# A change to a kernel

A Trainium2 kernel in raw Bass. Each change is traced through the code before it is run; then its result is given, and at the end why.

## The inputs

From the reference program:

~~~python
kernel_name = 'mk_flamingo_gated_d2_seqx_r8_74a391'
~~~

The reference program's inputs, by name, type and shape:

~~~text
x: float32 [8, 128, 128]
ctx_1024: float32 [8, 120, 128]
g_xattn: float32 [2]
g_ffn: float32 [2]
L0_xattn_ln_gamma: float32 [128]
L0_xattn_ln_beta: float32 [128]
L0_xattn_w_q: float32 [128, 1024]
L0_xattn_w_kv: float32 [128, 2048]
L0_xattn_w_out: float32 [1024, 128]
L0_xattn_b_out: float32 [128]
L0_xattn_gate: float32 [1]
L0_ffn_gate_w: float32 [128, 8]
L0_ffn_gate_b: float32 [8]
L0_ffn_w1: float32 [8, 128, 256]
L0_ffn_b1: float32 [8, 256]
L0_ffn_w2: float32 [8, 256, 128]
L0_ffn_b2: float32 [8, 128]
L1_xattn_Wq: float32 [128, 128]
L1_xattn_bq: float32 [128]
L1_xattn_Wk: float32 [128, 128]
L1_xattn_bk: float32 [128]
L1_xattn_Wv: float32 [128, 128]
L1_xattn_bv: float32 [128]
L1_ffn_Wr1: float32 [128, 32]
L1_ffn_br1: float32 [32]
L1_ffn_Wr2: float32 [32, 8]
L1_ffn_br2: float32 [8]
L1_ffn_Ws1: float32 [128, 512]
L1_ffn_bs1: float32 [512]
L1_ffn_Ws2: float32 [512, 128]
L1_ffn_bs2: float32 [128]
L1_ffn_We1: float32 [8, 128, 512]
L1_ffn_be1: float32 [8, 512]
L1_ffn_We2: float32 [8, 512, 128]
L1_ffn_be2: float32 [8, 128]
~~~

## The kernel

This version passes the check below. Parts that the changes do not touch are left out, as marked.

~~~python
import concourse.bass as bass
from concourse import mybir
from contextlib import ExitStack
F32 = mybir.dt.float32
F32R = mybir.dt.float32r
BF16 = mybir.dt.bfloat16
I32 = mybir.dt.int32
U32 = mybir.dt.uint32
ALU = mybir.AluOpType
ACT = mybir.ActivationFunctionType
AX = mybir.AxisListType.X
BANKS = 8
EPS = 1e-5
def flamingo_kernel(nc: bass.Bass, t, out: bass.AP):
    B, TOK, C = t["x"].shape
    SK = t["ctx_1024"].shape[1]
    INNER = t["L0_xattn_w_q"].shape[1]
    DH = 64
    H = INNER // DH
    CH = INNER // 128
    N = B * TOK
    HALF = N // 2
    HB = B // 2
    KHALF = HB * SK
    SCALE0 = float(DH) ** -0.5
    SCALE1 = float(C) ** -0.5
    E = t["L0_ffn_w1"].shape[0]
    HID0 = t["L0_ffn_w1"].shape[2]
    HC0 = HID0 // 128
    HID1 = t["L1_ffn_We1"].shape[2]
    HC1 = HID1 // 128
    R1 = t["L1_ffn_Wr1"].shape[1]
    HG = 4
    GROUPS = H // HG
    STEPS = B * GROUPS
    TILES = 2 * HALF // 128 + E - 1
    TG = 4
    TGROUPS = -(-TILES // TG)
    SLOTS = TILES * 128
    PAGES = HALF // 128
    RING = 3
    CW = C + 2
    FREE = 1 + 2 * HALF
    def group_tiles(g):
        return range(TG * g, min(TG * (g + 1), TILES))
    LT, LPV, LY = 3, 4, 7
    X0, X0N = "x", "x normed"
    schedule = []
    def expert_units(p):
        return [(1, p, e) for e in range(E)]
    def route_items(n, p):
        return [("logits", n, p), ("top", n, p), ("hot", n, p), ("weights", n, p), ("wT", n, p), ("b2", n, p)]
    def tile_items(lag=2):
        for j in range(TILES + lag):
            if j < TILES:
                if j % TG == TG - 2 and j // TG + 1 < TGROUPS:
                    schedule.append(("gT", j // TG + 1))
                schedule.append(("upt", j))
            if j >= lag:
                schedule.append(("dnt", j - lag))
    def norm_items(n, p):
        return [("stats", n, p), ("xhat", n, p), ("xT", n, p)]
    AHEAD = 7
# ... lines 64 to 66 left out
    unit_at = {unit: u for u, unit in enumerate(units)}
    chunks_of = {1: HC0, 3: HC1}
    def add_units(mine, between):
        rest = list(between)
        def some():
            if rest:
                schedule.extend(rest.pop(0))
        for n, p, e in mine:
            u = unit_at[(n, p, e)]
            schedule.extend(("up", n, p, e, c) for c in range(chunks_of[n]))
            some()
            if u:
                schedule.append(("down", *units[u - 1]))
            some()
        return rest
    def parts_of(unit):
        return [("part", *unit, i) for i in range(HB)]
    def add_second_units(mine, between, last, into_last):
        rest = list(between)
        summed = []
        def some():
            if rest:
                schedule.extend(rest.pop(0))
        for unit in mine:
            schedule.extend(("up", *unit, c) for c in range(0, HC1 // 2))
            if last is not None and last[0] == 1:
                schedule.append(("down", *last))
                last = None
            schedule.extend(summed)
            some()
            schedule.extend(("up", *unit, c) for c in range(HC1 // 2, HC1))
            some()
            if last is not None:
                schedule.extend(parts_of(last)[0:HB // 2])
                some()
                schedule.extend(parts_of(last)[HB // 2:])
                some()
                summed = [("down", *last)]
            last = unit
        schedule.extend(parts_of(last)[0:HB // 2])
        schedule.extend(summed)
        schedule.extend(into_last)
        schedule.extend(parts_of(last)[HB // 2:])
        schedule.append(("down", *last))
        return rest
    def one_by_one(items):
        return [[item] for item in items]
    schedule += [("ctxT", 0), ("split", "w_v", 0), ("split", "w_v", 1), ("ctxT", 1)]
    schedule += [("v0", 0, 0), ("v0", 0, 1), ("stats", X0, 0), ("v0", 1, 0), ("v0", 1, 1)]
    schedule += [("split", "w_k", 0), ("xhat", X0, 0), ("stats", X0, 1), ("v0", 2, 0), ("v0", 2, 1)]
    schedule += [("stats", X0N, 0), ("split", "w_k", 1), ("xhat", X0, 1), ("v0", 3, 0), ("v0", 3, 1)]
    schedule += [("cols",), ("xhat", X0N, 0), ("stats", X0N, 1), ("v0", 4, 0), ("v0", 4, 1)]
    schedule += [("split", "w_q", 0), ("xhat", X0N, 1), ("split", "w_q", 1)]
    schedule += [("v0", b, p) for b in range(5, B) for p in range(2)]
    for c in range(CH):
        schedule += [("k0", c, p) for p in range(2)]
        schedule += {3: [("xT", 0, 0)], 4: [("xT", 0, 1)], 7: [("xbias", 0)]}.get(c, [])
    schedule += [("q0", c, 0) for c in range(CH)]
    for c in range(CH):
        schedule += [("attend", c), ("q0", c, 1)]
        if c >= 4 and c % 2 == 0:
            schedule.append(("split", "w1", (c - 4) // 2))
    first_done = HB * GROUPS - 1 + LY + 1
    early = first_done - 5
    ahead = {early: ("stats", 1, (0, HB // 2)), early + 1: ("xhat", 1, (0, HB // 2))}
    spaced = dict(zip((0, 1, 4, 7, 8, 9, 10, 12), [("stats", 1, (HB // 2, HB)), ("xhat", 1, (HB // 2, HB)),
                                                   ("xT", 1, 0), *route_items(1, 0)[:-1]]))
    tail = expert_units(0)[:3]
    for i in range(CH, STEPS + LY):
        schedule.append(("attend", i))
        if 4 <= i < 4 + 2 * E and i % 2 == 0:
            schedule.append(("split", "w1", (i - 4) // 2))
        if i in ahead:
            schedule.append(ahead[i])
        if i - first_done in spaced:
            schedule.append(spaced[i - first_done])
        if i in (STEPS, STEPS + 2, STEPS + 4):
            add_units([tail.pop(0)], [])
    n_tail = 3 - len(tail)
    def with_gaps(items, after):
        return [part for item in items for part in ([[item], []] if item[0] in after else [[item]])]
    attend1 = {p: with_gaps(norm_items(2, p) + [("q1", p), ("s1", p), ("s1exp", p), ("pT1", p), ("o1", p)], ("xhat",))
               for p in range(2)}
    into_ff1 = [[("stats", 3, 0)], [("xhat", 3, 0)], [], [], [("xT", 3, 0)], [("r1", 0)],
                [("xbias", 3, 0), ("logits", 3, 0), ("lexp", 3, 0)]]
    splits = [("split", "we1", i) for i in range(E + 1)]
    rest = add_units(expert_units(0)[n_tail:], [[("stats", 1, 1), ("b2", 1, 0)]] + one_by_one(
        [("xhat", 1, 1), ("k1", 0), ("xT", 1, 1), ("logits", 1, 1), ("top", 1, 1), ("v1", 0),
         ("hot", 1, 1), ("weights", 1, 1), ("k1", 1), ("v1", 1), ("wT", 1, 1), ("b2", 1, 1)]))
    chain = [[]] + attend1[0] + into_ff1
    chain = [(rest[k] if k < len(rest) else []) + items for k, items in enumerate(chain)]
    chain = [splits[k:k + 1] + items for k, items in enumerate(chain)]
    chain[0] = [("consts",)] + chain[0]
    rest = add_units(expert_units(1), chain)
    scatters = [("scatter", i) for i in range(HB)]
    rest = [[("stats", 2, 1)], sum(rest, []), [("xhat", 2, 1)], [("xT", 2, 1)], [("q1", 1)],
            [("s1", 1), ("s1exp", 1)], [("top", 3, 0), ("tau", 0)], [("hot", 3, 0), ("weights", 3, 0)], [("pT1", 1)],
            [("wT", 3, 0), ("o1", 1), ("stats", 3, 1)],
            [], [("xhat", 3, 1), ("b2", 3, 0)], [("xT", 3, 1)], [("r1", 1)],
            [("logits", 3, 1), ("lexp", 3, 1), ("xbias", 3, 1)], [("top", 3, 1), ("hot", 3, 1)], [],
            [("rank",), *scatters],
            [("tiles",)], [("pages",)], [("tau", 1)], [("weights", 3, 1)],
            [("wT", 3, 1), ("bias",)], [("b2", 3, 1)]]
    rest = add_second_units(ahead_of_tiles, rest, units[unit_at[ahead_of_tiles[0]] - 1], [("gT", 0)])
    for items in rest:
        schedule.extend(items)
    tile_items()
    add_second_units(behind_tiles, [], None, [])
    schedule.insert(-1, ("comb",))
    def by_scalar(item):
        return item[0] == "v0" or item[2] == 1 or (item[0] == "q0" and item[1] % 2 == 1)
    def part_key(item):
        _, n, p, e, i = item
        return ("down2" if (n, p, e) == units[-1] and i >= HB // 2 else "down", n, p, e)
    fill_at = {}
    fills_of_bank = [0] * BANKS
    def plan(key, bank):
        fill_at[key] = (bank, fills_of_bank[bank])
        fills_of_bank[bank] += 1
    FILLS = ("ctxT", "cols", "v0", "k0", "xT", "q0", "logits", "wT", "b2", "k1", "v1", "q1", "s1", "pT1", "o1",
             "r1", "up", "rank", "bias", "gT", "upt")
    S0_BANKS = (0, 1, 5, 7)
    turn = downs = 0
    step = -1
    for item in schedule:
        if item[0] in FILLS and 0 <= step < STEPS + LY - 1:
            spare = (4, 6) if item[0] == "q0" else (0, 1) if item[0] == "up" else (6,)
            plan(item, spare[turn % len(spare)])
            turn += 1
        elif item[0] in FILLS:
            plan(item, turn % 6)
            turn += 1
        elif item[0] == "dnt" or (item[0] == "down" and item[1] == 1):
            plan(item, 6 + downs % 2)
            downs += 1
        elif item[0] == "part" and (item[4] == 0 or item[1:] == (*units[-1], HB // 2)):
            plan(part_key(item), 6 + downs % 2)
            downs += 1
        elif item[0] == "attend":
            i = step = item[1]
            if i < STEPS and i % 2 == 0:
                plan(("s0", i), S0_BANKS[i % 4])
                plan(("s0", i + 1), S0_BANKS[i % 4 + 1])
            if 0 <= i - LT < STEPS:
                plan(("pT0", i - LT), 2 + i % 2)
            if 0 <= i - LPV < STEPS and (i - LPV) % 2:
                plan(("o0", i - LPV), 4)
            if 0 <= i - LY < STEPS and (i - LY) % GROUPS == GROUPS - 1:
                plan(("y0", (i - LY) // GROUPS), 6)
    with ExitStack() as ctx:
        def sb(name, shape, dt=F32):
            return ctx.enter_context(nc.sbuf_tensor(f"{name}_sb", shape, dt))
        def sem(name):
            return ctx.enter_context(nc.semaphore(name))
        bank = [ctx.enter_context(nc.psum_tensor(f"bank{i}", [128, 512], F32)) for i in range(BANKS)]
        bank_full = [sem(f"bank_full{i}") for i in range(BANKS)]
        bank_read = [sem(f"bank_read{i}") for i in range(BANKS)]
        def ps(key):
            return bank[fill_at[key][0]]
        def full(key):
            return bank_full[fill_at[key][0]]
        def read(key):
            return bank_read[fill_at[key][0]]
        def wait_full(eng, key):
            b, n = fill_at[key]
            eng.wait_ge(bank_full[b], n + 1)
        def wait_read(eng, key):
            b, n = fill_at[key]
            eng.wait_ge(bank_read[b], n + 1)
        def open_bank(eng, key):
            b, n = fill_at[key]
            if n:
                eng.wait_ge(bank_read[b], n)
            return bank[b]
        x = sb("x", [128, B, C])
        ctx_tok = sb("ctx_tok", [SK, B, C])
        ctxT = sb("ctxT", [C, B * SK])
        xnT_hi, xnT_lo = sb("xnT_hi", [C, N], F32R), sb("xnT_lo", [C, N], F32R)
        xhat_wide = sb("xhat", [128, B, CW])
        xhat = xhat_wide[:, :, 0:C]
        xnT = sb("xnT", [C, N])
        w_q = sb("w_q", [C, INNER])
        w_kv = sb("w_kv", [C, 2 * INNER])
        w_out = sb("w_out", [128, CH, C])
        w1 = sb("w1", [C, E, HID0])
        w2 = sb("w2", [128, E, HC0, C])
        with ExitStack() as turn1:
            def sb1(name, shape, dt=F32):
                return turn1.enter_context(nc.sbuf_tensor(f"{name}_sb", shape, dt))
            w_q_hi, w_q_lo = sb1("w_q_hi", [C, INNER], F32R), sb1("w_q_lo", [C, INNER], F32R)
        we2 = sb("we2", [128, E + 1, HC1, C])
        wqkv1 = sb("wqkv1", [C, 3, C])
        gate_w = sb("gate_w", [C, E])
        wr1 = sb("wr1", [C, R1])
        wr2 = sb("wr2", [R1, E])
        b2_0 = sb("b2_0", [E, C])
        b2_1 = sb("b2_1", [E, C])
        ROW_B1, ROW_BE1, ROW_BS1 = 0, E * HC0, E * HC0 + E * HC1
        ROW_G = ROW_BS1 + HC1
        ROWS = ROW_G + 5
        col_rows_all = sb("col_rows", [128, CW])
        col_rows, zero_rows = col_rows_all[0:ROWS, 0:128], col_rows_all[64:128]
        cols = sb("cols", [128, ROWS])
        GAMMA, BETA, BQ, BK, BR1 = range(ROW_G, ROW_G + 5)
        b_out_row = sb("b_out_row", [128, C])
        bv_row = sb("bv_row", [SK, C])
        bs2_row = sb("bs2_row", [128, C])
        gate_b_row = sb("gate_b_row", [128, E])
        br2_row = sb("br2_row", [128, E])
        gates = sb("gates", [128, 5])
        tanhs = sb("tanhs", [128, 5])
        gA = sb("gA", [128, 1])
        ident = sb("ident", [128, 128])
        iota_e = sb("iota_e", [128, E])
        minus_half = sb("minus_half", [128, B])
        stats = sb("stats", [128, B, 6])
        mv = sb("mv", [128, B, 2])
        veps = sb("veps", [128, B])
        rstd = sb("rstd", [128, B])
        logits = sb("logits", [128, B, E])
        probs = sb("probs", [128, B, E])
        small = sb("small", [128, B])
        small2 = sb("small2", [128, B])
        psum1 = sb("psum1", [128, B])
        top = sb("top", [128, B, 8])
        top_at = sb("top_at", [128, B, 8], U32)
        top_atf = sb("top_atf", [128, B, 8])
        topw = sb("topw", [128, B, 2])
        wts = sb("wts", [128, B, E])
        wtsT = ctx_tok[0:E, :, :].rearrange("p b c -> p (b c)")
        with ExitStack() as turn1:
            ctxT_hi, ctxT_lo = sb1("ctxT_hi", [C, B * SK], F32R), sb1("ctxT_lo", [C, B * SK], F32R)
        with ExitStack() as turn1:
            w1_hi, w1_lo = sb1("w1_hi", [C, E, HID0], F32R), sb1("w1_lo", [C, E, HID0], F32R)
        w1_after = sb("w1_after", [C, 2 * E * HID0])
        hot = sb("hot", [128, 2, B, E])
        hotw = sb("hotw", [128, 2, HB, E])
        pT0_all = sb("pT0", [128, 2, HG, 128])
        pT0_own = pT0_all[0:SK]
        p0_ring = sb("p0", [128, 4, HG, SK])
        negmax = sb("negmax", [128, 2, HG])
        sum0 = sb("sum0", [128, 2, HG])
        recip0 = sb("recip0", [128, 2, HG])
        p0 = [p0_ring[:, (i + 2) % 4] for i in range(4)]
        with ExitStack() as turn1:
            w_v_hi, w_v_lo = sb1("w_v_hi", [C, INNER], F32R), sb1("w_v_lo", [C, INNER], F32R)
            w_k_hi, w_k_lo = sb1("w_k_hi", [C, INNER], F32R), sb1("w_k_lo", [C, INNER], F32R)
        with ExitStack() as turn1:
            qT = sb1("qT", [128, CH, N])
            kT = sb1("kT", [128, CH, B * SK])
            v0 = sb1("v0", [SK, B, H, DH])
        we1 = sb("we1", [C, E + 1, HID1])
        we1_hi, we1_lo = sb("we1_hi", [C, E + 1, HID1], F32R), sb("we1_lo", [C, E + 1, HID1], F32R)
        be1 = sb("be1", [E, HID1])
        before_m = sb("before_m", [128, 128], BF16)
        ones_m = sb("ones_m", [128, 128], BF16)
        lower_e = sb("lower_e", [128, E, E])
        iota_j = sb("iota_j", [128, TILES])
        iota_p = sb("iota_p", [128, 1])
        filled = sb("filled", [128, PAGES])
        sel = sb("sel", [128, HB + 1, E], BF16)
        more = sb("more", [128, E, PAGES])
        tiles_of = sb("tiles_of", [128, E])
        lowers = sb("lowers", [128, E, E])
        start_of = sb("start_of", [128, E])
        slot_of = sb("slot_of", [128, HB, E])
        slot_k = sb("slot_k", [128, 2, HB, E])
        slot_f = sb("slot_f", [128, 2, HB])
        slots = sb("slots", [128, 2, HB], I32)
        targets = sb("targets", [128, TILES], I32)
        target_f = sb("target_f", [128, TILES])
        second = sb("second", [128, TILES])
        pad_f = sb("pad_f", [128, TILES])
        free_row = sb("free_row", [128, TILES])
        skipped = sb("skipped", [128, E])
        page_of = sb("page_of", [128, TILES], I32)
        page_f = sb("page_f", [128, TILES])
        past = sb("past", [128, TILES, E])
        tile_ef = sb("tile_ef", [128, TILES])
        tile_e = sb("tile_e", [128, TILES], I32)
        tile_hot = sb("tile_hot", [E, TILES])
        bias_t = sb("bias_t", [128, HC1, TILES])
        comb_w = sb("comb_w", [128, HB, 2])
        hT = sb("hT", [128, 2, HC1, HALF])
        q1T = sb("q1T", [C, N])
        k1T = sb("k1T", [C, B * SK])
        v1 = sb("v1", [SK, B, C])
        r1T = sb("r1T", [R1, N])
        p1 = p0_ring[:].rearrange("p r h k -> p (r h) k")[:, 0:B, :]
        pT1 = w_out[0:SK]
        oT = w_kv[:, :].rearrange("p (r c q) -> p r c q", r=2, q=128)
        def w1_tile(j):
            per = E * HID0 // HID1
            if j < per:
                return w1[:].rearrange("p e h -> p (e h)")[:, HID1 * j:HID1 * (j + 1)]
            if j < 2 * per:
                return w2[:].rearrange("p e k c -> p (e k c)")[:, HID1 * (j - per):HID1 * (j - per + 1)]
            return w1_after[:, HID1 * (j - 2 * per):HID1 * (j - 2 * per + 1)]
        x_rows_wide = w_kv[:, 0:TILES * CW].rearrange("p (j c) -> p j c", c=CW)
        x_rows = x_rows_wide[:, :, 0:C]
        y_of = w_q[:, :].rearrange("p (k b c) -> p k b c", k=2, c=C)
        xsT = pT0_all[:].rearrange("p r h q -> p r (h q)")
        hT_t = p0_ring[:].rearrange("p r h k -> p (r h k)")[:, 0:RING * HC1 * 128] \
            .rearrange("p (r c q) -> p r c q", r=RING, q=128)
        xs_hbm = nc.dram_tensor("xs_hbm", (E * HALF + 128, CW), F32).ap()
        ys_hbm = nc.dram_tensor("ys_hbm", (FREE + SLOTS, C), F32).ap()
        pT0_in_w_q = w_q[0:SK, :].rearrange("p (r h q) -> p r h q", r=2, q=128)
        pT0 = [pT0_own[:, 0], pT0_own[:, 1], pT0_in_w_q[:, 0], pT0_in_w_q[:, 1]]
        split_turn = {0: 0, 1: 2, 3: 4}
        parts = {
            "w_v": (w_kv[:, INNER:], w_v_hi[:], w_v_lo[:]),
            "w_k": (w_kv[:, 0:INNER], w_k_hi[:], w_k_lo[:]),
            "w_q": (w_q[:], w_q_hi[:], w_q_lo[:]),
            "w1": tuple(w[:].rearrange("p e h -> p (e h)") for w in (w1, w1_hi, w1_lo)),
            "we1": tuple(w[:].rearrange("p e h -> p (e h)") for w in (we1, we1_hi, we1_lo)),
        }
        loaded = {}
        for name in ("ctx_0", "ctx_1", "x", "w_v", "w_k", "w_q", "w_out", "cols", "w1", "w2", "we1", "we2", "wqkv1",
                     "router", "rows", "b_out", "gates", "be1", "xs_clear"):
            loaded[name] = sem(f"loaded_{name}")
        zeroed = sem("zeroed")
# ... lines 388 to 423 left out
        def split_cols(name, i):
            width = HID0 if name == "w1" else 512
            return slice(width * i, width * (i + 1))
        def half_of(p):
            if isinstance(p, tuple):
                return slice(*p)
            return slice(HB * p, HB * (p + 1))
        def bcast_rows(src, rows):
            return src.rearrange("(a n) -> a n", a=1).partition_broadcast(rows)
        block = ctx.enter_context(nc.Block())
        LOAD_COUNT = {"cols": 8, "rows": 4, "gates": 3, "router": 5, "wqkv1": 3, "we1": 2, "we2": 2}
        def wait_loaded(eng, name):
            eng.wait_ge(loaded[name], 16 * LOAD_COUNT.get(name, 1))
        row = lambda v: v.rearrange("(a n) -> a n", a=1)
        @block.sync
        def _(sp):
            def load(dst, src, name):
                sp.dma_start(dst, src).then_inc(loaded[name], 16)
            load(ctx_tok[:, 0:HB], t["ctx_1024"][0:HB].rearrange("b s c -> s b c"), "ctx_0")
            load(w_kv[:, INNER:], t["L0_xattn_w_kv"][:, INNER:], "w_v")
            load(ctx_tok[:, HB:B], t["ctx_1024"][HB:B].rearrange("b s c -> s b c"), "ctx_1")
            load(x[:], t["x"].rearrange("b s c -> s b c"), "x")
            load(w_kv[:, 0:INNER], t["L0_xattn_w_kv"][:, 0:INNER], "w_k")
            load(w_q[:], t["L0_xattn_w_q"], "w_q")
            sp.wait_ge(zeroed, 1)
            load(col_rows[ROW_B1:ROW_BE1, :], t["L0_ffn_b1"].rearrange("e (k p) -> (e k) p", p=128), "cols")
            load(col_rows[ROW_BE1:ROW_BS1, :], t["L1_ffn_be1"].rearrange("e (k p) -> (e k) p", p=128), "cols")
            load(col_rows[ROW_BS1:ROW_G, :], t["L1_ffn_bs1"].rearrange("(k p) -> k p", p=128), "cols")
            load(col_rows[GAMMA:GAMMA + 1, :], row(t["L0_xattn_ln_gamma"]), "cols")
            load(col_rows[BETA:BETA + 1, :], row(t["L0_xattn_ln_beta"]), "cols")
            load(col_rows[BQ:BQ + 1, :], row(t["L1_xattn_bq"]), "cols")
            load(col_rows[BK:BK + 1, :], row(t["L1_xattn_bk"]), "cols")
            load(col_rows[BR1:BR1 + 1, 0:R1], row(t["L1_ffn_br1"]), "cols")
            load(gates[:, 0:2], bcast_rows(t["g_xattn"], 128), "gates")
            load(gates[:, 2:4], bcast_rows(t["g_ffn"], 128), "gates")
            load(gates[:, 4:5], bcast_rows(t["L0_xattn_gate"], 128), "gates")
            load(b_out_row[:], bcast_rows(t["L0_xattn_b_out"], 128), "b_out")
            load(w_out[:], t["L0_xattn_w_out"].rearrange("(k p) c -> p k c", p=128), "w_out")
            load(w1[:], t["L0_ffn_w1"].rearrange("e c h -> c e h"), "w1")
            load(w2[:], t["L0_ffn_w2"].rearrange("e (k p) c -> p e k c", p=128), "w2")
            wait_full(sp, ("q0", CH - 1, 1))
            load(we2[:, 0:E], t["L1_ffn_We2"].rearrange("e (k p) c -> p e k c", p=128), "we2")
            load(we2[:, E], t["L1_ffn_Ws2"].rearrange("(k p) c -> p k c", p=128), "we2")
            load(xs_hbm.rearrange("(j s) c -> s j c", s=64),
                 zero_rows.unsqueeze(1).broadcast_to([64, E * HALF // 64 + 2, CW]), "xs_clear")
            wait_full(sp, ("s0", STEPS - 1))
            wait_full(sp, ("o0", STEPS - 1))
            load(we1[:, 0, :], t["L1_ffn_Ws1"], "we1")
            load(we1[:, 1:], t["L1_ffn_We1"].rearrange("e c h -> c e h"), "we1")
            load(be1[:], t["L1_ffn_be1"], "be1")
            e_regs = [ctx.enter_context(sp.register(f"w1_of_tile{j}")) for j in range(TILES)]
            page_regs = [ctx.enter_context(sp.register(f"page_of_tile{j}")) for j in range(TILES)]
            sp.wait_ge(tile_e_ready, 1)
            sp.reg_load(e_regs, tile_e[0:1, :])
            sp.reg_load(page_regs, page_of[0:1, :])
            wait_read(sp, ("down", 1, 1, E - 1))
            def load_w1(js):
                for j in js:
                    e = sp.snap(e_regs[j], min_val=0, max_val=E - 1)
                    sp.dma_start(w1_tile(j), t["L1_ffn_We1"][bass.ds(e, 1), :, :].rearrange("a c h -> (a c) h")) \
                        .then_inc(w1_landed[j], 16)
            load_w1(range(0, TG))
            sp.wait_ge(scattered, 16 * 2 * HB)
            pages = xs_hbm.rearrange("(j s) c -> j s c", s=128)
            for g in range(TGROUPS):
                for j in group_tiles(g):
                    page = sp.snap(page_regs[j], min_val=0, max_val=E * PAGES)
                    sp.dma_start(x_rows_wide[:, j, :], pages[bass.ds(page, 1), :, :].rearrange("a s c -> (a s) c")) \
                        .then_inc(xs_landed[j], 16)
                load_w1(range(TG * (g + 1), min(TG * (g + 2), TILES)))
            sp.wait_ge(returned, 16 * TILES)
            for i in range(HB):
                for k in range(2):
                    at = HALF * k + 1 + 128 * i
                    sp.dma_start(y_of[:, k, i, :], ys_hbm[at:at + 128, :]).then_inc(gathered[i], 16)
            for i, b in enumerate([*range(HB, B), *range(0, HB, 2)]):
                sp.wait_ge(x_ready, i + 1 if b >= HB else HB + b + 1)
                sp.dma_start(out[b], x[:, b, :]).then_inc(stored, 16)
            sp.wait_ge(stored, 16 * B)
        @block.gpsimd
        def _(pool):
# ... lines 505 to 513 left out
            def load(dst, src, name):
                pool.dma_start(dst, src).then_inc(loaded[name], 16)
# ... lines 516 to 530 left out
            for item in schedule:
# ... lines 532 to 571 left out
                elif item[0] == "scatter":
                    i = item[1]
                    if i == 0:
                        pool.wait_ge(slots_ready, 1)
                        pool.wait_ge(loaded["xs_clear"], 16)
                    else:
                        pool.wait_ge(scattered, 16 * 2 * i)
                    for k in range(2):
# ... lines 580 to 599 left out
        def _(act):
            def copy_out(key, dst, src):
                wait_full(act, key)
                nc.scalar.copy(dst, src).then_inc(read(key), 1)
            shifted = biases1 = 0
            gates_done = False
            for item in schedule:
                kind = item[0]
                if kind == "split":
# ... lines 609 to 612 left out
                    nc.scalar.copy(hi[:, at], raw[:, at]).then_inc(hi_ready, 1)
                elif kind == "v0":
                    _, b, p = item
                    copy_out(item, v0[:, b, H // 2 * p:H // 2 * (p + 1), 0:DH],
                             ps(item)[0:SK, :].rearrange("p (h d) -> p h d", d=DH))
                elif kind == "k0" and item[2] == 1:
# ... lines 619 to 622 left out
                    copy_out(item, kT[:, item[1], KHALF:2 * KHALF], ps(item)[:, 0:KHALF])
                elif kind == "q0" and by_scalar(item):
                    _, c, p = item
                    wait_full(act, item)
                    nc.scalar.mul(qT[:, c, HALF * p:HALF * (p + 1)], ps(item)[:, :], SCALE0).then_inc(read(item), 1)
                elif kind == "attend":
# ... lines 629 to 636 left out
                    if 0 <= j < STEPS and j % 2:
                        b, half = j // GROUPS, (j % GROUPS) // 2
                        if b >= 2:
                            wait_full(act, ("y0", b - 2))
                        copy_out(("o0", j), oT[:, b % 2, half * CH // 2:(half + 1) * CH // 2, :],
                                 ps(("o0", j))[:, :].rearrange("p (c q) -> p c q", q=128))
                    if i < STEPS and i % 2 == 0:
# ... lines 644 to 664 left out
                elif kind == "s1exp":
# ... lines 666 to 669 left out
                    for i, b in enumerate(range(HB * p, HB * (p + 1))):
                        nc.scalar.activation(p1[:, b, :], ps(key)[:, SK * i:SK * (i + 1)], ACT.Exp,
                                             bias=small[:, b:b + 1], accum_out=psum1[:, b:b + 1]) \
                            .then_inc(read(key) if i == HB - 1 else probs1_ready, 1)
                elif kind == "up":
                    _, n, p, e, c = item
                    u = unit_at[(n, p, e)]
# ... lines 677 to 679 left out
                    if n == 1:
                        col = ROW_B1 + e * HC0 + c
                    else:
                        col = (ROW_BE1 + e * HC1 if e < E else ROW_BS1) + c
                    nc.scalar.activation(hT[:, u % 2, c, :], ps(item)[:, :], ACT.Relu if n == 1 else ACT.Silu,
                                         bias=cols[:, col:col + 1]).then_inc(read(item), 1)
                elif kind == "upt":
# ... lines 687 to 700 left out
        def _(dve):
            chain = [0]
            def link(ins):
                chain[0] += 1
                ins.then_inc(dve_chain, 1)
                dve.wait_ge(dve_chain, chain[0])
            def copy_out(key, dst, src):
                wait_full(dve, key)
                nc.vector.tensor_copy(dst, src).then_inc(read(key), 1)
            def split_two(raw, hi, lo, signal):
                link(nc.vector.tensor_copy(hi, raw))
                nc.vector.tensor_tensor(lo, raw, hi.bitcast(F32), ALU.subtract).then_inc(signal, 1)
            def attend(i):
                if i < STEPS:
# ... lines 715 to 719 left out
                    if i % 2:
                        nc.vector.tensor_reduce(negmax[:, 1, :], s, AX, ALU.max, negate=True).then_inc(bias0_ready, 1)
                    else:
                        link(nc.vector.tensor_reduce(negmax[:, 0, :], s, AX, ALU.max))
                        if i >= 4:
# ... lines 725 to 728 left out
                if 0 <= j < STEPS:
                    if j % 2:
                        wait_read(dve, ("s0", j))
                    else:
                        dve.wait_ge(exps0_ready, j // 2 + 1)
                    link(nc.vector.tensor_reduce(sum0[:, j % 2, :], p0[j % 4], AX, ALU.add))
# ... lines 735 to 751 left out
            for item in schedule:
                kind = item[0]
                if kind == "ctxT":
                    at = slice(KHALF * item[1], KHALF * (item[1] + 1))
                    copy_out(item, ctxT[:, at], ps(item)[:, 0:KHALF])
                    wait_read(dve, item)
                    split_two(ctxT[:, at], ctxT_hi[:, at], ctxT_lo[:, at], ctx_split)
                    if item[1] == 1:
                        wait_loaded(dve, "x")
# ... lines 761 to 770 left out
                elif kind == "k0" and item[2] == 0:
                    copy_out(item, kT[:, item[1], 0:KHALF], ps(item)[:, 0:KHALF])
                elif kind == "q0" and not by_scalar(item):
                    wait_full(dve, item)
                    nc.vector.tensor_scalar(qT[:, item[1], 0:HALF], ps(item)[:, :], SCALE0, None, ALU.mult) \
                        .then_inc(read(item), 1)
                elif kind == "stats":
                    _, n, p = item
                    src = xhat if n == X0N else x
                    bs = half_of(p)
                    for b in range(bs.start, bs.stop):
# ... lines 782 to 787 left out
                elif kind == "xhat":
                    _, n, p = item
                    src = xhat if n == X0N else x
                    norms += 1
                    dve.wait_ge(rstd_ready, norms)
# ... lines 793 to 795 left out
                    if n == X0:
                        link(last)
                    else:
                        last.then_inc(xhat_ready, 1)
                elif kind == "xT":
# ... lines 801 to 803 left out
                    if n == 0:
                        wait_read(dve, ("cols",))
                        nc.vector.tensor_scalar(dst, ps(item)[:, :], cols[:, GAMMA:GAMMA + 1],
                                                cols[:, BETA:BETA + 1], ALU.mult, ALU.add).then_inc(read(item), 1)
                    else:
                        nc.vector.tensor_copy(dst, ps(item)[:, :]).then_inc(read(item), 1)
                    if n in split_turn:
# ... lines 811 to 813 left out
                elif kind == "xbias":
                    if item[1] == 0:
# ... lines 816 to 818 left out
                        bias, gate, bs = b_out_row, gA[:, 0:1], slice(0, B)
                    else:
                        wait_loaded(dve, "rows")
                        bias, gate, bs = bs2_row, tanhs[:, 3:4], half_of(item[2])
# ... lines 823 to 827 left out
                elif kind == "logits":
                    _, n, p = item
                    bs = half_of(p)
                    lg = ps(item)[:, 0:HB * E].rearrange("p (b e) -> p b e", e=E)
                    bias = (gate_b_row if n == 1 else br2_row)[:].unsqueeze(1).broadcast_to([128, HB, E])
                    wait_full(dve, item)
                    nc.vector.tensor_tensor(logits[:, bs], lg, bias, ALU.add).then_inc(read(item), 1)
# ... lines 835 to 871 left out
                elif kind == "weights":
                    _, n, p = item
                    bs = half_of(p)
                    gate = tanhs[:, 2:3] if n == 1 else tanhs[:, 3:4]
                    if n == 3:
                        exps += 1
# ... lines 878 to 881 left out
                        if p == 1:
                            nc.vector.tensor_scalar(comb_w[:], topw[:, bs, :], gate, None, ALU.mult)
                    tw = topw if n == 3 else top
                    for k in range(2):
                        last = nc.vector.tensor_tensor(hotw[:, k], hot[:, k, bs],
# ... lines 887 to 1015 left out
                elif kind == "down":
                    _, n, p, e = item
                    wait_full(dve, item)
                    for i, b in enumerate(range(HB * p, HB * (p + 1))):
                        key = part_key(("part", n, p, e, i)) if n == 3 else item
                        if key != item and i == HB // 2:
                            wait_full(dve, key)
                        w = wts[:, b, e:e + 1] if e < E else tanhs[:, 3:4]
                        last = nc.vector.scalar_tensor_tensor(out=x[:, b, :], in0=ps(key)[:, C * i:C * (i + 1)],
                                                              scalar=w, in1=x[:, b, :], op0=ALU.mult, op1=ALU.add)
# ... lines 1026 to 1031 left out
        def _(pe):
            def attend(i):
                if i < STEPS and i % 2 == 0:
                    b, g = i // GROUPS, i % GROUPS
                    dst = [open_bank(pe, ("s0", i)), open_bank(pe, ("s0", i + 1))]
                    for j in range(HG):
                        c = (g // 2) * HG + j
                        if b % HB == 0:
                            wait_read(pe, ("q0", c, b // HB))
                            wait_read(pe, ("k0", c, b // HB))
                        for odd in range(2):
# ... lines 1043 to 1057 left out
                if 0 <= m < STEPS and m % 2:
# ... lines 1059 to 1063 left out
                    if half == 0:
                        wait_read(pe, ("v0", b, 0))
                        wait_read(pe, ("v0", b, 1))
                    for j in range(HG):
                        for odd in range(2):
                            last = nc.tensor.matmul(dst[DH * odd:DH * (odd + 1), 128 * j:128 * (j + 1)],
                                                    v0[:, b, 2 * (half * HG + j) + odd, :],
                                                    pT0[(m - 1 + odd) % 4][:, j, :], start=True, stop=True)
                    last.then_inc(full(key), 1)
                m = i - LY
                if 0 <= m < STEPS and m % GROUPS == GROUPS - 1:
# ... lines 1075 to 1080 left out
                    wait_read(pe, ("o0", m - 2))
                    for c in range(CH):
                        last = nc.tensor.matmul(dst[:, 0:C], oT[:, b % 2, c, :], w_out[:, c, :],
                                                start=(c == 0), stop=(c == CH - 1))
                    last.then_inc(full(key), 1)
            seen = set()
            def first(name):
                if name not in seen:
                    seen.add(name)
                    wait_loaded(pe, name)
            def product(dst, lhsT, rhs, cols_l, cols_r):
                (lh, ll), (rh, rl) = lhsT, rhs
                nc.tensor.matmul(dst, lh[:, cols_l], rl[:, cols_r], start=True, stop=False)
                nc.tensor.matmul(dst, lh[:, cols_l], rh[:, cols_r], start=False, stop=False)
                return nc.tensor.matmul(dst, ll[:, cols_l], rh[:, cols_r], start=False, stop=True)
            ctx_parts = (ctxT_hi, ctxT_lo)
            xn_parts = (xnT_hi, xnT_lo)
            xhats = weight_sets = 0
# ... lines 1099 to 1101 left out
            for item in schedule:
# ... lines 1103 to 1109 left out
                if kind == "part":
                    _, n, p, e, i = item
                    key = part_key(item)
                    if i == 0 or (i == HB // 2 and key[0] == "down2"):
                        open_bank(pe, key)
                        first("we2")
                        for c in range(HC1):
                            wait_read(pe, ("up", n, p, e, c))
                    for c in range(HC1):
                        last = nc.tensor.matmul(ps(key)[:, C * i:C * (i + 1)],
# ... lines 1120 to 1132 left out
                elif kind == "cols":
                    first("cols")
                    last = nc.tensor.transpose(dst[:, 0:ROWS], col_rows, ident[0:ROWS, 0:ROWS])
                elif kind == "v0":
                    _, b, p = item
                    first("w_v")
                    wait_read(pe, ("ctxT", b // HB))
                    if b < 2:
                        last = nc.tensor.matmul(dst[0:SK, :], ctxT[:, SK * b:SK * (b + 1)],
                                                w_kv[:, INNER + 512 * p:INNER + 512 * (p + 1)],
                                                start=True, stop=True)
                    else:
                        pe.wait_ge(lo_ready_dve, p + 1)
                        pe.wait_ge(ctx_split, b // HB + 1)
# ... lines 1147 to 1154 left out
                elif kind == "xT":
                    _, n, p = item
                    pe.wait_ge(xhat_ready, xhats)
                    for i in range(HB):
                        last = nc.tensor.transpose(dst[:, 128 * i:128 * (i + 1)], xhat[:, HB * p + i, :], ident[:])
                elif kind == "q0":
                    _, c, p = item
                    first("w_q")
# ... lines 1163 to 1166 left out
                elif kind == "logits":
                    _, n, p = item
                    first("router")
                    wait_read(pe, ("xT", n, p) if n == 1 else ("r1", p))
                    src, w = (xnT, gate_w) if n == 1 else (r1T, wr2)
                    for i in range(HB):
                        b = HB * p + i
# ... lines 1174 to 1181 left out
                elif kind == "b2":
                    _, n, p = item
                    wait_read(pe, ("wT", n, p))
                    for i in range(HB):
                        b = HB * p + i
                        last = nc.tensor.matmul(dst[:, C * i:C * (i + 1)], wtsT[:, 128 * b:128 * (b + 1)],
                                                (b2_0 if n == 1 else b2_1)[:], start=True, stop=True)
                elif kind == "k1":
                    p = item[1]
# ... lines 1191 to 1212 left out
                elif kind == "pT1":
                    for i in range(HB):
                        if i < HB - 1:
                            probs1 += 1
                            pe.wait_ge(probs1_ready, probs1)
                        else:
                            wait_read(pe, ("s1", item[1]))
                        last = nc.tensor.transpose(dst[0:SK, 128 * i:128 * (i + 1)], p1[:, HB * item[1] + i, :],
# ... lines 1221 to 1229 left out
                elif kind == "r1":
# ... lines 1231 to 1233 left out
                    last = nc.tensor.matmul(dst[0:R1, :], wr1[:], xnT[:, HALF * p:HALF * (p + 1)],
                                            start=True, stop=True)
                elif kind == "up":
                    _, n, p, e, c = item
                    pe.wait_ge(x_split, split_turn[n] + p + 1)
                    if n == 1:
                        pe.wait_ge(lo_ready_pool, 4 + e + 1)
                        at = HID0 * e + 128 * c
                    else:
                        i = (e + 1) % (E + 1)
                        pe.wait_ge(lo_ready_pool, 4 + E + i + 1)
                        at = HID1 * i + 128 * c
                    last = product(dst[:, :], parts["w1" if n == 1 else "we1"][1:], xn_parts, slice(at, at + 128),
                                   slice(HALF * p, HALF * (p + 1)))
                elif kind == "rank":
# ... lines 1249 to 1285 left out
                elif kind == "down":
                    _, n, p, e = item
                    first("w2")
                    chunks = chunks_of[n]
                    for c in range(chunks):
                        wait_read(pe, ("up", n, p, e, c))
                    slot = unit_at[(n, p, e)] % 2
                    for i in range(HB):
                        for c in range(chunks):
                            last = nc.tensor.matmul(dst[:, C * i:C * (i + 1)], hT[:, slot, c, 128 * i:128 * (i + 1)],
                                                    w2[:, e, c, :], start=(c == 0), stop=(c == chunks - 1))
                last.then_inc(full(item), 1)
_OUT = ((8, 128, 128), "float32")
def kernel(**inputs):
    import numpy as _np
    import concourse.bacc as _bacc
    from concourse import mybir as _mybir
    from concourse.bass_utils import run_bass_kernel_spmd as _run
    nc = _bacc.Bacc("TRN2", target_bir_lowering=False, num_devices=1)
    arrays, tensors = {}, {}
    for name, value in inputs.items():
        a = _np.ascontiguousarray(value)
        arrays[f"in_{name}"] = a
        tensors[name] = nc.dram_tensor(f"in_{name}", a.shape, _mybir.dt.from_np(a.dtype),
                                       kind="ExternalInput").ap()
    out = nc.dram_tensor("out_0", _OUT[0], _mybir.dt.from_np(_np.dtype(_OUT[1])), kind="ExternalOutput").ap()
# ... lines 1312 to 1315 left out
~~~

## The check

Each version is built for the chip and then run in the instruction-level simulator with its race detector on. The run must end, and the outputs must be finite and agree with the reference within bounds. A version can fail by a data race, a semaphore race, a deadlock, NaN or inf, wrong values, a read of memory that it has not written, or a refusal by the build. The simulator fills memory that was never written with NaN and refuses most reads of bytes that still belong to an earlier tile.

## Change 1, to the kernel above

~~~diff
--- before.py
+++ after.py
@@ -117,7 +117,7 @@
     schedule += [("stats", X0N, 0), ("split", "w_k", 1), ("xhat", X0, 1), ("v0", 3, 0), ("v0", 3, 1)]
     schedule += [("cols",), ("xhat", X0N, 0), ("stats", X0N, 1), ("v0", 4, 0), ("v0", 4, 1)]
     schedule += [("split", "w_q", 0), ("xhat", X0N, 1), ("split", "w_q", 1)]
-    schedule += [("v0", b, p) for b in range(5, B) for p in range(2)]
+    late_values = [("v0", b, p) for b in range(5, B) for p in range(2)]
     for c in range(CH):
         schedule += [("k0", c, p) for p in range(2)]
         schedule += {3: [("xT", 0, 0)], 4: [("xT", 0, 1)], 7: [("xbias", 0)]}.get(c, [])
@@ -134,6 +134,8 @@
     tail = expert_units(0)[:3]
     for i in range(CH, STEPS + LY):
         schedule.append(("attend", i))
+        if late_values:
+            schedule.append(late_values.pop(0))
         if 4 <= i < 4 + 2 * E and i % 2 == 0:
             schedule.append(("split", "w1", (i - 4) // 2))
         if i in ahead:
@@ -190,7 +192,7 @@
     step = -1
     for item in schedule:
         if item[0] in FILLS and 0 <= step < STEPS + LY - 1:
-            spare = (4, 6) if item[0] == "q0" else (0, 1) if item[0] == "up" else (6,)
+            spare = (4, 6) if item[0] in ("q0", "v0") else (0, 1) if item[0] == "up" else (6,)
             plan(item, spare[turn % len(spare)])
             turn += 1
         elif item[0] in FILLS:
@@ -254,6 +256,7 @@
             def sb1(name, shape, dt=F32):
                 return turn1.enter_context(nc.sbuf_tensor(f"{name}_sb", shape, dt))
             w_q_hi, w_q_lo = sb1("w_q_hi", [C, INNER], F32R), sb1("w_q_lo", [C, INNER], F32R)
+            w_v_hi, w_v_lo = sb1("w_v_hi", [C, INNER], F32R), sb1("w_v_lo", [C, INNER], F32R)
         we2 = sb("we2", [128, E + 1, HC1, C])
         wqkv1 = sb("wqkv1", [C, 3, C])
         gate_w = sb("gate_w", [C, E])
@@ -295,8 +298,6 @@
         wts = sb("wts", [128, B, E])
         wtsT = ctx_tok[0:E, :, :].rearrange("p b c -> p (b c)")
         with ExitStack() as turn1:
-            ctxT_hi, ctxT_lo = sb1("ctxT_hi", [C, B * SK], F32R), sb1("ctxT_lo", [C, B * SK], F32R)
-        with ExitStack() as turn1:
             w1_hi, w1_lo = sb1("w1_hi", [C, E, HID0], F32R), sb1("w1_lo", [C, E, HID0], F32R)
         w1_after = sb("w1_after", [C, 2 * E * HID0])
         hot = sb("hot", [128, 2, B, E])
@@ -309,7 +310,6 @@
         recip0 = sb("recip0", [128, 2, HG])
         p0 = [p0_ring[:, (i + 2) % 4] for i in range(4)]
         with ExitStack() as turn1:
-            w_v_hi, w_v_lo = sb1("w_v_hi", [C, INNER], F32R), sb1("w_v_lo", [C, INNER], F32R)
             w_k_hi, w_k_lo = sb1("w_k_hi", [C, INNER], F32R), sb1("w_k_lo", [C, INNER], F32R)
         with ExitStack() as turn1:
             qT = sb1("qT", [128, CH, N])
@@ -347,6 +347,8 @@
         tile_hot = sb("tile_hot", [E, TILES])
         bias_t = sb("bias_t", [128, HC1, TILES])
         comb_w = sb("comb_w", [128, HB, 2])
+        with ExitStack() as turn1:
+            ctxT_hi, ctxT_lo = sb1("ctxT_hi", [C, B * SK], F32R), sb1("ctxT_lo", [C, B * SK], F32R)
         hT = sb("hT", [128, 2, HC1, HALF])
         q1T = sb("q1T", [C, N])
         k1T = sb("k1T", [C, B * SK])
@@ -462,6 +464,7 @@
             load(w1[:], t["L0_ffn_w1"].rearrange("e c h -> c e h"), "w1")
             load(w2[:], t["L0_ffn_w2"].rearrange("e (k p) c -> p e k c", p=128), "w2")
             wait_full(sp, ("q0", CH - 1, 1))
+            wait_full(sp, ("v0", B - 1, 1))
             load(we2[:, 0:E], t["L1_ffn_We2"].rearrange("e (k p) c -> p e k c", p=128), "we2")
             load(we2[:, E], t["L1_ffn_Ws2"].rearrange("(k p) c -> p k c", p=128), "we2")
             load(xs_hbm.rearrange("(j s) c -> s j c", s=64),
~~~

### Trace

1. Hunks in order.
- Six v0 items (b=5..7, p=0,1) leave the prologue.
- They reappear one each after attend 8..13.
- Their banks come from (4,6).
- w_v_hi/lo join w_q_hi/lo in the stack before we2.
- ctxT_hi/lo leave the place before w1_hi/lo.
- w_v_hi/lo leave the place beside w_k_hi/lo.
- ctxT_hi/lo get a scope of their own between comb_w and hT.
- SP gains `wait_full(sp, ("v0", B - 1, 1))` ahead of the we2 load.

2. Sizes. INNER=1024 (two p of 512), so CH=8, H=16, GROUPS=4, STEPS=32, N=1024, HALF=512. The we1 splits of width 512, read at `HID1 * i`, give HID1=512, HC1=4. hT_t needs 3·4·128=1536 of the 16·SK columns in p0_ring, so SK is 128. E=8 with HID0=256 fits x_rows (15·130=1950 of 2048) and the row count 57 below 64.

3. Do banks shift? Fills before attend 0: ctxT 2, v0 10, cols 1, k0 16, xT 2, q0 8 = 39, formerly 45. The difference of 6 leaves both %6 and %2 unchanged, and it is made good by attend 13. q0(5,1) takes turn 44, bank 4. v0 after attend 8 takes turn 47, bank 6; then 4, 6, 4, 6, 4.

4. Can the new fills deadlock? After attend 9 bank 4 holds o0(5). The passing q0(5,1), also read by ACT, follows o0(1) in bank 4 after attend 5, so ACT must release o0 within the same attend. After attend 10 bank 6 holds y0(0). The passing logits after attend 30 follows y0(5) in bank 6 while DVE takes logits before attend 31, so y0 is released by attend 30. The same even-step pattern serves attend 10. Part of attend is left out; the printed order shows no cycle.

5. Are late values ready in time? b=5 is first used at m=21, attend 25, with `wait_read(pe, ("v0", b, 0))` and the p=1 wait ahead. The last late item follows attend 13. That closes it.

6. w_v_hi/lo: the scope holds 4·4096=16384 bytes. After its close we2 takes 9·4·128·4=18432 bytes at that start, covering everything. The we2 DMA waits for the last q0 and last v0 fills, and TensorE matmuls complete in program order. Both reader groups are finished.

7. ctxT_hi/lo: 1024·4=4096 bytes each. What owned the new address before? The earlier scope with qT, kT and v0 (32768 bytes each) closes, and `we1 = sb("we1", ...)` starts again at its base. Call the base T: qT is T+0..32768, kT ..65536, v0 ..98304.

8. Offset of the new scope: we1, we1_hi, we1_lo 3·18432=55296; be1 2048 gives 57344; the small tensors through comb_w add about 3.2 KB, giving about 60550. Thus ctxT_hi is about 60550..64650 and ctxT_lo about 64650..68740. The first covers the end of kT (chunk 7 is 61440..65536), the second the start of v0[:, 0] (65536..69632). Small padding moves this little. A smaller E would move it down inside kT or qT, still under live data.

9. Are those lifetimes disjoint? DVE, item ctxT 0: `copy_out`, then `wait_read(dve, item)`, then `split_two(... ctxT_lo[:, at], ctx_split)`, whose lo write covers about 64650..66700. PE v0(0,0) waits for DVE only by `wait_read(pe, ("ctxT", b // HB))`, a signal raised by the copy before the split; for b<2 it does not wait ctx_split. ACT then runs `copy_out(item, v0[:, b, ...])` after the fill, writing 65536..67584. Nothing orders this ACT write with the DVE split write, and the bytes 65536..66700 are shared.

10. Further damage: v0(1,*) uses raw operands too, while v0(2,*) reads the split ctxT through product after ctx_split, with v0[:, 0] in the same bytes. k0(7,*) results land in kT chunk 7, on ctxT_hi, and the late v0 items after attend 8..13 read ctxT_hi afterwards. Wrong values would follow even on a lucky schedule.

11. The other overlay, ctxT under hT: hT is first written by ACT at an up after attend 32, behind ACT's copy of v0(7,1), hence behind all PE reads of ctxT_hi/lo. That side is safe. w1_hi no longer shares bytes with ctxT. The move guarded the later owner and left out the earlier scope of qT, kT and v0.

12. Weighing: schedule, banks and w_v placement hold. The ctxT placement over live kT and v0 fails. The unordered DVE and ACT writes at the first v0 items come before any output comparison, so a data race is the forecast, with wrong values as the runner-up.

Verdict before the run: it fails with a data race (chance of passing: 4 in 100).

### Result

The version read memory that it had not written, or went out of bounds.

~~~text
RuntimeError: Attempt to read data for sbuf tensor ctxT_hi_sb (id: 104) accessed memory that's potentially conflicting with
  - v0_sb (line 257, 
~~~

## Trying a fix

Step 10 found it: v0 results share bytes with the split context. The refused read is of ctxT_hi_sb (id 104), the other owner v0_sb; line 257 is the allocation line in sb1, and the message stops there. Appending ctxT_hi/lo behind v0 in its scope keeps all four apart.

~~~diff
--- before.py
+++ after.py
@@ -316,4 +316,5 @@
             kT = sb1("kT", [128, CH, B * SK])
             v0 = sb1("v0", [SK, B, H, DH])
+            ctxT_hi, ctxT_lo = sb1("ctxT_hi", [C, B * SK], F32R), sb1("ctxT_lo", [C, B * SK], F32R)
         we1 = sb("we1", [C, E + 1, HID1])
         we1_hi, we1_lo = sb("we1_hi", [C, E + 1, HID1], F32R), sb("we1_lo", [C, E + 1, HID1], F32R)
@@ -348,6 +349,4 @@
         bias_t = sb("bias_t", [128, HC1, TILES])
         comb_w = sb("comb_w", [128, HB, 2])
-        with ExitStack() as turn1:
-            ctxT_hi, ctxT_lo = sb1("ctxT_hi", [C, B * SK], F32R), sb1("ctxT_lo", [C, B * SK], F32R)
         hT = sb("hT", [128, 2, HC1, HALF])
         q1T = sb("q1T", [C, N])
~~~

qT, kT, v0 and both context parts now have disjoint bytes, and the owners placed there later are written only after the late v0 products. The risk is space: with SK at 96, which the message suggests, the printed tensors reach about 210600 of about 212,800 bytes, so it should fit narrowly. A left-out wait around bank 4 or 6 could still hide a deadlock, but q0 and logits already pass the same pattern. Chance of passing: 80 in 100.

The patched version was refused by the build.

~~~text
AssertionError: ran out of SBUF while allocating tensor ctxT_hi_sb (dt.float32r[128, 960]); need 3840B, have 32B (base=229312, top=229344)
  line 1314, in kernel: flamingo_kernel(nc, tensors, out)
  line 318, in flamingo_kernel: ctxT_hi, ctxT_lo = sb1("ctxT_hi", [C, B * SK], F32R), sb1("ctxT_lo", [C, B * SK], F32R)
  line 257, in sb1: return turn1.enter_context(nc.sbuf_tensor(f"{name}_sb", shape, dt))
~~~

### A second try, on top of the first

The build shows that the first patch fell short on space. The refused ctxT_hi_sb holds 960 columns, so SK is 120, not the 96 forecast; it needs 3840 bytes, and between base 229312 and top 229344 only 32 remain. ctxT_lo needs as much again. The 7680 bytes must therefore share a place that is idle until the last late v0 product. The place before w1_hi/lo, of 16384 bytes, is large enough, but "split w1" items at attends 4 to 12 write it while v0 after attends 8 to 13 still reads the context parts. A repair can put ctxT_hi/lo back there and start those eight splits after attend 14. They then end at attend 28, before the first up item behind attend 32.

~~~diff
--- before.py
+++ after.py
@@ -125,6 +125,4 @@
     for c in range(CH):
         schedule += [("attend", c), ("q0", c, 1)]
-        if c >= 4 and c % 2 == 0:
-            schedule.append(("split", "w1", (c - 4) // 2))
     first_done = HB * GROUPS - 1 + LY + 1
     early = first_done - 5
@@ -137,6 +135,6 @@
         if late_values:
             schedule.append(late_values.pop(0))
-        if 4 <= i < 4 + 2 * E and i % 2 == 0:
-            schedule.append(("split", "w1", (i - 4) // 2))
+        if 14 <= i < 14 + 2 * E and i % 2 == 0:
+            schedule.append(("split", "w1", (i - 14) // 2))
         if i in ahead:
             schedule.append(ahead[i])
@@ -299,4 +297,6 @@
         wtsT = ctx_tok[0:E, :, :].rearrange("p b c -> p (b c)")
         with ExitStack() as turn1:
+            ctxT_hi, ctxT_lo = sb1("ctxT_hi", [C, B * SK], F32R), sb1("ctxT_lo", [C, B * SK], F32R)
+        with ExitStack() as turn1:
             w1_hi, w1_lo = sb1("w1_hi", [C, E, HID0], F32R), sb1("w1_lo", [C, E, HID0], F32R)
         w1_after = sb("w1_after", [C, 2 * E * HID0])
@@ -316,5 +316,4 @@
             kT = sb1("kT", [128, CH, B * SK])
             v0 = sb1("v0", [SK, B, H, DH])
-            ctxT_hi, ctxT_lo = sb1("ctxT_hi", [C, B * SK], F32R), sb1("ctxT_lo", [C, B * SK], F32R)
         we1 = sb("we1", [C, E + 1, HID1])
         we1_hi, we1_lo = sb("we1_hi", [C, E + 1, HID1], F32R), sb("we1_lo", [C, E + 1, HID1], F32R)
~~~

ACT writes the first w1_hi block only after copying v0(7,1), whose full wait follows every TensorE read of ctxT_hi/lo. The lo writes likely wait on hi_ready, so they follow too. The eight splits keep their order and counts, and the peak returns to 229312 bytes. What can still fail is a left-out wait in the split or attend code, or a deadlock around banks 4 and 6 that neither run reached. Chance of passing: 82 in 100.

The patched version passed the check.

The run confirms the shared place before `w1_hi`/`w1_lo` and the later "split w1" items; the patched version was not run on a chip. It cures the fault and gives up the early w1 splits, which start ten attends later. At Try 1's SK of 96 its pair would have fitted: from SK 120 to 96 the tensors `ctxT`, `p0_ring` and `kT` shrink by 8448 bytes together and the appended pair adds 6144, which makes 227008 from the build's 229312, below the top of 229344. Try 1's "SK at 96, which the message suggests" was only the lower bound; the message it had then gives no size. Try 2's lo wait guesses at left-out lines.

## Why change 1 failed

The deciding rule is the checker's refusal to read bytes that belong to another tensor; the overlap follows from the code. Before the change, all `v0` items ended before attend 0, and the first "split w1" came after attend 4. A chip would be harmed too: the late items after attend 8 would multiply overwritten operands (not run). The space refusal has its own rule: an appended pair raises the scope's peak by its whole size.

The trace in hindsight. Steps 7 to 10 found the right stack region, and step 12 forecast the wrong class. Step 12 said the unordered writes "come before any output comparison" and never asked whether the checker's refusal to read another tensor's bytes would fire first. Step 10 had already stated such reads.

Step 2's "SK is 128" was assumed: `RING * HC1 * 128` only gives a lower bound of 96, and slices such as `pT0_all[0:SK]` hint at fewer than 128 rows. The build's 960 columns give 120. With it `kT` takes 30720 bytes and `v0` starts at 63488, not at step 7's 65536. By step 8's offset, `ctxT_hi` is about 60550..64390, so it covers the end of `kT` and also the start of `v0[:, 0]`, which step 8 gave to `ctxT_lo` alone.

The shared bytes of step 9 move but remain: the first half of `ctxT_lo`, about 64390..66310, lies in `v0[:, 0]`. Step 10's claim about `kT` chunk 7 holds as well. Its `v0(2,*)` meets `v0[:, 0]` only through `ctxT_lo`, because columns 240 to 359 of `ctxT_hi` lie in `kT` chunk 7. The columns of `ctxT_hi` that lie in `v0[:, 0]` start at about 734. They are read by the DVE subtract of the second half and by the late `v0` items, and likely by `k0` with p=1, whose operands are in left-out lines. The printed part of the message does not say which read was refused. The patched version has neither overlay.

To carry over. When a scoped buffer is moved behind another closed scope in raw Bass, compare its byte range with every earlier tenant of that stack region as well as the later one, over the whole range of any unprinted dimension. If a live tensor shares the bytes, test the checker's ownership refusal before forecasting a race.
